# A change to a kernel

A Trainium2 kernel in raw Bass. Each change is traced through the code before it is run; then its result is given, and at the end why.

## The inputs

From the reference program:

~~~python
kernel_name = 'mk_adaln_d1_jaxref_r4_e0b12a'
_drawn_inputs = setup_inputs
def setup_inputs(seed: int=0):
    np.random.seed(seed)
    _w = jnp.asarray
    def _L0_attn_setup():
        import jax, jax.numpy as jnp
        import numpy as np
        key = jax.random.key(seed)
        k1, k2, k3 = jax.random.split(key, 3)
        N, S, D = (8, 512, 256)
        x = jax.random.normal(k1, (N, S, D), dtype=jnp.float32)
        std = np.sqrt(2.0 / D).astype(np.float32)
        w_lhs = jax.random.normal(k2, (1, 1, D), dtype=jnp.float32) * std
        w_rhs = jax.random.normal(k3, (1, 1, D), dtype=jnp.float32) * std
        return {'x': x, 'w_lhs': w_lhs, 'w_rhs': w_rhs}
    _L0_attn_in = _L0_attn_setup()
    def _L0_ffn_setup():
        import jax, jax.numpy as jnp
        import numpy as np
        HIDDEN = 256
        INTER = 1024
        key = jax.random.key(seed)
        k1, k2, k3, k4, k5 = jax.random.split(key, 5)
        hidden_states = jax.random.normal(k1, (4, 512, HIDDEN), dtype=jnp.float32)
        W1 = jax.random.normal(k2, (HIDDEN, INTER), dtype=jnp.float32) * (1.0 / np.sqrt(HIDDEN))
        b1 = jax.random.normal(k3, (INTER,), dtype=jnp.float32) * 0.02
        W2 = jax.random.normal(k4, (INTER, HIDDEN), dtype=jnp.float32) * (1.0 / np.sqrt(INTER))
        b2 = jax.random.normal(k5, (HIDDEN,), dtype=jnp.float32) * 0.02
        return {'hidden_states': hidden_states, 'W1': W1, 'b1': b1, 'W2': W2, 'b2': b2}
    _L0_ffn_in = _L0_ffn_setup()
    _L0_c = _w((lambda *s: np.random.randn(*s).astype(np.float32) * 0.05)(8, 256))
    _L0_wmod = _w((lambda *s: np.random.randn(*s).astype(np.float32) * 0.05)(256, 6 * 256) * 256 ** (-0.5))
    _d = {'L0_attn_x': _L0_attn_in['x'], 'L0_attn_w_lhs': _L0_attn_in['w_lhs'], 'L0_attn_w_rhs': _L0_attn_in['w_rhs'], 'L0_ffn_W1': _L0_ffn_in['W1'], 'L0_ffn_b1': _L0_ffn_in['b1'], 'L0_ffn_W2': _L0_ffn_in['W2'], 'L0_ffn_b2': _L0_ffn_in['b2'], 'L0_c': _L0_c, 'L0_wmod': _L0_wmod}
    _x0 = _d['L0_attn_x']
    _d['L0_attn_x'] = jax.random.normal(jax.random.fold_in(jax.random.key(seed), 1), (8, 1024, 256), dtype=_x0.dtype)
    del _x0
    return _d
def setup_inputs(seed=0):
    import zlib
    import numpy as np
    out = dict(_drawn_inputs(seed))
    spreads = {}
    factors = {'L0_attn_w_lhs': 8.0, 'L0_attn_w_rhs': 8.0, 'L0_ffn_b1': 8.0, 'L0_ffn_b2': 8.0}
    for name, (base, spread) in spreads.items():
        noise = np.random.default_rng([zlib.crc32(name.encode()), seed]).standard_normal(out[name].shape)
        drawn = base * np.exp(spread * noise) if base else spread * noise
        out[name] = jnp.asarray(drawn.astype(out[name].dtype))
    for name, factor in factors.items():
        out[name] = (out[name] * factor).astype(out[name].dtype)
    return out
~~~

## The kernel

This version passes the check below. Parts that the changes do not touch are left out, as marked.

~~~python
from contextlib import ExitStack
import concourse.bass as bass
from concourse import mybir
F32 = mybir.dt.float32
F32R = mybir.dt.float32r
ALU = mybir.AluOpType
ACT = mybir.ActivationFunctionType
P = 128
EPS = 1e-5
STEPS = {
    "pe": """
        F.0- F.1- SC.0 SC.1 SC.2 T2.1- SC.3 SC.4 F.2- SC.5 F.3- F.4- G.0- G.1- SC.6 SC.7 G.2- F.5- G.3- MB.0
# ... lines 13 to 24 left out
    """,
    "pool": """
        N2.1- F.0- F.1- F.2- F.3- XC.0 XC.1 XC.2 F.4- XC.3 F.5- F.6- L1.0+ F.7- F.8- N1.0+ F.9- F.10- F.11-
        F.12- L1.1+ N1.1+ L2.0 F.13- N2.0 F.14- F.15- L2.1
    """,
# ... lines 30 to 63 stand in the diff
    def __init__(self, orders, which, col_base, feature_base):
        suffixes = {"-": "prev", "+": "next"}
        self.steps = {}
        for engine, order in orders.items():
            self.steps[engine] = []
# ... lines 69 to 72 left out
        self.has = which
# ... lines 74 to 86 left out
    def add(name, which, col_base, feature_base, steps=STEPS):
# ... lines 88 to 96 left out
def block_kernel(nc, x, w_lhs, w_rhs, W1, b1, W2, b2, cT, wmod, out):
    NB, ROWS, D = x.shape
    FF = W1.shape[1]
    T = ROWS // P
    DK = D // P
    FT = FF // P
    HR = ROWS // 2
    HT = T // 2
    RING = 3
    VW = D + 2
# ... lines 107 to 110 left out
    PH = phases(NB)
    x_rows = x.rearrange("b (h t p) d -> b h p t d", p=P, h=2)
    out_rows = out.rearrange("b (h t p) d -> b h p t d", p=P, h=2)
    mod_rows = nc.dram_tensor("mod_rows", [NB, 4, D], F32, kind="Internal").ap()
    with ExitStack() as ctx:
        sb = lambda name, shape, dt=F32: ctx.enter_context(nc.sbuf_tensor(name, shape, dt))
        psum = lambda name, shape: ctx.enter_context(nc.psum_tensor(name, shape, F32))
        sem = lambda name: ctx.enter_context(nc.semaphore(name))
        ident = sb("ident", [P, P])
        W1hi, W1lo = sb("W1hi", [P, DK, FF], F32R), sb("W1lo", [P, DK, FF], F32R)
        W2hi, W2lo = sb("W2hi", [P, FT, D], F32R), sb("W2lo", [P, FT, D], F32R)
        b1T, b2T = sb("b1T", [P, FT]), sb("b2T", [P, DK])
# ... lines 123 to 133 stand in the diff
        ln1, ln2 = sb("ln1", [P, HT, D]), sb("ln2", [P, HT, D])
        featT = sb("featT", [P, DK, HR])
        hid = sb("hid", [P, 2, HR])
        hid_hi, hid_lo = sb("hid_hi", [P, RING, HR], F32R), sb("hid_lo", [P, RING, HR], F32R)
        h2hi, h2lo = sb("h2hi", [P, DK, ROWS], F32R), sb("h2lo", [P, DK, ROWS], F32R)
        stats, stats1 = sb("stats", [P, HT, 6]), sb("stats1", [P, HT, 6])
        mv1, nm1, rs1 = sb("mv1", [P, T, 2]), sb("nm1", [P, T]), sb("rs1", [P, T])
        mv2, nm2, rs2 = sb("mv2", [P, T, 2]), sb("nm2", [P, T]), sb("rs2", [P, T])
        var_eps, half_power = sb("var_eps", [P, HT]), sb("half_power", [P, HT])
        row_max = sb("row_max", [P, T])
# ... lines 144 to 151 stand in the diff
        sig1 = hid[:, 1, 64:64 + DK * NB].rearrange("p (k b) -> p k b", b=NB)
        sig2 = hid[:, 1, 128:128 + DK * NB].rearrange("p (k b) -> p k b", b=NB)
        signs = hid[:, 1, 256:256 + 2 * DK * NB].rearrange("p (m k b) -> p m k b", m=2, k=DK)
        mags = hid[:, 1, 320:320 + 2 * DK * NB].rearrange("p (m k b) -> p m k b", m=2, k=DK)
        row_cols = hid[:, 0, 256:256 + NB * 4 * DK]
        by_batch = hid[0:NB * 4 * DK, 0, 384:384 + P]
        score = [psum("score0", [P, ROWS]), psum("score1", [P, ROWS])]
        col = [psum("col0", [P, HR]), psum("col1", [P, HR])]
        acc = psum("acc", [P, 2, 2, D])
        mod_a_ps = score[1][:, 0:2 * DK * NB]
# ... lines 162 to 167 stand in the diff
        mods_stored = sem("mods_stored")
        ln1_in = sem("ln1_in")
        x_in = [sem("x_in0"), sem("x_in1")]
        attn_mod_in, gb_b2_in, gb_in = sem("attn_mod_in"), sem("gb_b2_in"), sem("gb_in")
        stored = [sem("stored0"), sem("stored1")]
        passed = sem("passed")
        const_ready, pool_const = sem("const_ready"), sem("pool_const")
        silu_step, sig_step = sem("silu_step"), sem("sig_step")
        modT_mm, mod_mm, mod_step = sem("modT_mm"), sem("mod_mm"), sem("mod_step")
        row_cols_ready = sem("row_cols_ready")
        modT_ready, mods_ready = sem("modT_ready"), sem("mods_ready")
        w_hi_ready, w_ready = sem("w_hi_ready"), sem("w_ready")
# ... lines 180 to 186 stand in the diff
        ln1_stats, ln1_mv, ln1_eps, ln1_rstd, ln1_done = sem("ln1_stats"), sem("ln1_mv"), sem("ln1_eps"), sem("ln1_rstd"), sem("ln1_done")
        ln2_eps, ln2_rstd, ln2_done = sem("ln2_eps"), sem("ln2_rstd"), sem("ln2_done")
        v_ln, v_hi, v_done = sem("v_ln"), sem("v_hi"), sem("v_done")
        col_done, col_read = sem("col_done"), sem("col_read")
        mod_a_ready, mod_b_ready = sem("mod_a_ready"), sem("mod_b_ready")
        feat_hi, feat_done = sem("feat_hi"), sem("feat_done")
        hid_hi_done, hid_lo_done = sem("hid_hi_done"), sem("hid_lo_done")
        acc_first_done, acc_done, acc_mul, out_done = sem("acc_first_done"), sem("acc_done"), sem("acc_mul"), sem("out_done")
        def wait(eng, semaphore, value):
            if not (isinstance(value, int) and value <= 0):
                eng.wait_ge(semaphore, value)
        def wait_apart(eng, semaphore, value):
            eng.wait_ge(semaphore, value)
            eng.sem_inc(passed, 1)
# ... lines 201 to 207 left out
        block = ctx.enter_context(nc.Block())
        @block.sync
        def _(sp):
            sp.sem_inc(stored[1], 16)
            wmod_rows = wmod.rearrange("(k p) n -> p k n", p=P)
# ... lines 213 to 226 stand in the diff
            def part(b, ph):
                f = b - 1
                if "this" in ph.has:
                    wait(sp, av_read, T * b)
                    sp.dma_start(attn_mod[:].rearrange("p a d -> p (a d)"),
                                 mod_rows[b, 0:2, :].rearrange("a d -> (a d)").partition_broadcast(P)).then_inc(attn_mod_in, 16)
                if "prev" in ph.has:
                    sp.dma_start(gb_all[:], mod_rows[f, 2, :].partition_broadcast(P)).then_inc(gb_in, 16)
                if "this" in ph.has:
                    if ph is not PH["first"]:
# ... lines 237 to 244 stand in the diff
                    sp.dma_start(out_rows[f, 0], x_mlp[:, 0:HT, :]).then_inc(stored[0], 16)
                if "next" in ph.has:
                    sp.wait_ge(col_done, ph.col_base(b) + ph.jobs(COL_JOBS, ("TH", 0)) + DK)
                    sp.dma_start(ln1[:], x_rows[b + 1, 1]).then_inc(ln1_in, 16)
                    sp.wait_ge(xg_done, T // 2 * b + 2)
                    sp.dma_start(x_cur[:, 0:HT, :], x_rows[b + 1, 0]).then_inc(x_in[0], 16)
# ... lines 251 to 263 left out
        def _(pe):
# ... lines 265 to 267 left out
            def modulation_by_feature(parts, modT):
                for n, m in enumerate(parts):
                    for k in range(DK):
                        for kk in range(DK):
                            last = nc.tensor.matmul(modT[:, (n * DK + k) * NB:(n * DK + k + 1) * NB],
# ... lines 273 to 290 stand in the diff
                def second_layer(i):
                    slot, it = i % RING, i % FT
                    pe.wait_ge(hid_hi_done, NF * f + i + 1)
                    if i == 0:
# ... lines 295 to 297 left out
                    for tiles in [range(HT)] if it < FT - 1 else [range(0, 2), range(2, HT)]:
# ... lines 299 to 304 left out
                        for t in tiles:
                            o, lo = acc[:, t // 2, t % 2, :], hid_lo[:, slot, t * P:(t + 1) * P]
                            last = nc.tensor.matmul(o, lo, W2hi[:, it, :], start=False, stop=(it == FT - 1), skip_group_check=True)
                        if tiles[-1] == 1:
                            last.then_inc(acc_first_done, 1)
                    last.then_inc(acc_done, 1)
                for kind, n in ph.steps["pe"]:
# ... lines 312 to 320 stand in the diff
                            pe.wait_ge(sub_done, T * b)
                        else:
                            pe.wait_ge(scores_read, T * b + n - 1)
                        at = first_col[n]
                        for lo_col in range(0, ROWS, HR):
                            start_col = max(at, lo_col)
# ... lines 327 to 337 stand in the diff
                        for i in range(at // P):
                            if i == at // P - 1:
                                pe.wait_ge(scores_read, T * b + i + 1)
                            last = nc.tensor.transpose(score[n % 2][:, i * P:(i + 1) * P], S[:, i, n * P:(n + 1) * P], ident[:])
                        last.then_inc(scores_done, 1)
                    elif kind == "F":
                        half, it = n // FT, n % FT
                        if it == 0:
                            pe.wait_ge(feat_done, features + DK * half)
                        pe.wait_ge(col_read, c - 1)
                        tile, cols = slice(it * P, (it + 1) * P), slice(half * HR, (half + 1) * HR)
                        for kk in range(DK):
                            nc.tensor.matmul(col[cb][:], W1hi[:, kk, tile], h2hi[:, kk, cols], start=(kk == 0), stop=False)
                            nc.tensor.matmul(col[cb][:], W1hi[:, kk, tile], h2lo[:, kk, cols], start=False, stop=False)
                            last = nc.tensor.matmul(col[cb][:], W1lo[:, kk, tile], h2hi[:, kk, cols], start=False, stop=(kk == DK - 1))
# ... lines 353 to 358 stand in the diff
                    elif kind == "MD":
                        pe.wait_ge(row_cols_ready, 1)
# ... lines 361 to 370 stand in the diff
                        for kk in range(DK):
                            wait(pe, col_read, c + kk - 1)
                            for t in range(HT):
                                last = nc.tensor.transpose(col[(cb + kk) % 2][:, t * P:(t + 1) * P], ln[:, t, kk * P:(kk + 1) * P], ident[:])
                            last.then_inc(col_done, 1)
                    elif kind == "MB":
                        if ph is PH["first"]:
                            pe.wait_ge(w_ready, 2)
                        pe.wait_ge(scores_read, T * b + T)
                        for j in range(T):
                            last = nc.tensor.transpose(max_ps[:, j * P:(j + 1) * P], row_max[:, j:j + 1].broadcast_to([P, P]), ident[:])
# ... lines 382 to 397 stand in the diff
            over_batches(pe, part)
        @block.scalar
        def _(act):
            act.wait_ge(c_in, 16)
            nc.scalar.activation(sig, cT_sb, ACT.Exp, scale=-1.0).then_inc(sig_step, 1)
            def part(b, ph):
                f = b - 1
                column, features = ph.col_base(b), ph.feature_base(b)
                for kind, n in ph.steps["act"]:
# ... lines 407 to 409 left out
                    if kind == "F":
# ... lines 411 to 413 left out
                        nc.scalar.activation(hid[:, n % 2, :], col[cb][:], ACT.Relu, bias=b1T[:, n % FT:n % FT + 1]).then_inc(col_read, 1)
                        act.wait_ge(col_read, c + 1)
                        if n >= RING:
                            act.wait_ge(acc_done, NF * f + n - RING + 1)
                        nc.scalar.activation(hid_hi[:, n % RING, :], hid[:, n % 2, :], ACT.Copy).then_inc(hid_hi_done, 1)
                    elif kind in ("TH", "T2"):
# ... lines 420 to 426 stand in the diff
                        for kk in range(DK):
                            act.wait_ge(col_done, c + kk + 1)
                            wait(act, feat_done, q + kk - 1)
                            nc.scalar.activation(featT[:, kk, :], col[(cb + kk) % 2][:], ACT.Identity,
# ... lines 431 to 458 stand in the diff
                        act.wait_ge(sub_done, T * b + n + 1)
# ... lines 460 to 466 stand in the diff
        def _(dve):
            V_ = nc.vector
            V_.memset(half_power[:], -0.5).then_inc(const_ready, 1)
            V_.memset(V[:, :, D:D + 1].bitcast(F32), 1.0)
            V_.memset(V[:, :, D + 1:VW].bitcast(F32), 0.0)
            V_.memset(V[:, :, VW + D:VW + D + 1].bitcast(F32), 1.0)
            V_.memset(V[:, :, VW + D + 1:2 * VW].bitcast(F32), 0.0)
            def silu():
                dve.wait_ge(sig_step, 1)
                V_.tensor_scalar(sig1, sig, 1.0, None, ALU.add).then_inc(sig_step, 1)
                dve.wait_ge(sig_step, 2)
                V_.reciprocal(sig2, sig1).then_inc(sig_step, 1)
                dve.wait_ge(sig_step, 3)
                V_.tensor_tensor(siluT, cT_sb, sig2, ALU.mult).then_inc(silu_step, 1)
            def modulation_by_feature(first, modT):
                modT = modT.rearrange("p (n b) -> p b n", b=NB)
                for n in range(2):
                    V_.tensor_scalar(mod_cols[:, :, (first + n) * DK:(first + n + 1) * DK], modT[:, :, n * DK:(n + 1) * DK],
                                     1.0 - n, None, ALU.add).then_inc(modT_ready, 1)
# ... lines 486 to 503 left out
            def normalise(out_tiles, in_tiles, nm, rs, h, rstd_done, count, done):
                wait_apart(dve, rstd_done, count)
                for t in range(HT):
                    i = h * HT + t
                    last = V_.tensor_scalar(out_tiles[:, t, :], in_tiles[:, t, :], nm[:, i:i + 1], rs[:, i:i + 1], ALU.add, ALU.mult)
                last.then_inc(done, 1)
            def part(b, ph):
                f = b - 1
                features = ph.feature_base(b)
                for kind, n in ph.steps["dve"]:
                    q = features + ph.jobs(FEATURE_JOBS, (kind, n))
# ... lines 515 to 522 stand in the diff
                    elif kind == "SB":
                        tile = S[:, :, n * P:(n + 1) * P]
                        if n % HT == 0:
                            dve.wait_ge(max_done, 2 * b + n // HT + 1)
# ... lines 527 to 533 stand in the diff
                        e, product = T * b + n + 1, av_ps[n % 2][:, 0:D]
                        dve.wait_ge(av_done, e)
                        V_.reciprocal(inv_sum[:], av_ps[n % 2][:, D:D + 1]).then_inc(inv_ready, 1)
                        dve.wait_ge(inv_ready, e)
                        if n == 0:
                            dve.wait_ge(attn_mod_in, 16 * (b + 1))
                        V_.scalar_tensor_tensor(product, product, inv_sum[:], attn_mod[:, 0, :], ALU.mult, ALU.mult).then_inc(av_scaled, 1)
# ... lines 541 to 554 left out
                    elif kind == "L1":
# ... lines 556 to 559 left out
                        else:
                            dve.wait_ge(ln1_in, 16 * (2 * b + n + 1))
                        for t in range(HT):
                            source = x_cur[:, n * HT + t, :] if ph is PH["before"] else ln1[:, t, :]
                            V_.bn_stats(stats1[:, t, :], source).then_inc(ln1_stats, 1)
                        for t in range(HT):
                            wait_apart(dve, ln1_stats, e + t + 1)
# ... lines 567 to 578 stand in the diff
                        for kk in range(DK):
                            dve.wait_ge(feat_hi, q + kk + 1)
# ... lines 581 to 588 stand in the diff
                                V_.tensor_tensor(h2lo[:, kk, cols], featT[:, kk, :], h2hi[:, kk, cols].bitcast(F32),
                                                 ALU.subtract).then_inc(feat_done, 1)
                    elif kind == "OUT":
                        if n == 0:
                            dve.wait_ge(gb_in, 16 * b)
                            dve.wait_ge(xg_done, T // 2 * b)
                        for a in range(2):
                            if a == 0:
                                dve.wait_ge(acc_first_done, 2 * f + n + 1)
                            else:
                                dve.wait_ge(acc_done, NF * f + FT * (n + 1))
                            V_.tensor_tensor(acc[:, a, :, :], acc[:, a, :, :], gb_all[:].unsqueeze(1).broadcast_to([P, 2, D]),
                                             ALU.mult).then_inc(acc_mul, 1)
                            tiles = slice(n * HT + 2 * a, n * HT + 2 * a + 2)
# ... lines 603 to 621 stand in the diff
                    elif kind == "XG":
                        batch = b if n < 2 else f
                        if n in (0, 2):
                            wait(dve, stored[n // 2], 16 * batch if n == 0 else 32 * batch + 16)
                            dve.wait_ge(gb_b2_in, 16 * (batch + 1))
                        V_.tensor_tensor(x_mlp[:, 2 * n:2 * n + 2, :], x_cur[:, 2 * n:2 * n + 2, :],
                                        gb_b2[:].unsqueeze(1).broadcast_to([P, 2, D]), ALU.add).then_inc(xg_done, 1)
            over_batches(dve, part)
        @block.gpsimd
        def _(pool):
# ... lines 632 to 643 left out
            def normalise(out_tiles, in_tiles, nm, rs, h, rstd_done, count, done):
                wait_apart(pool, rstd_done, count)
                for t in range(HT):
                    i = h * HT + t
                    last = G.tensor_scalar(out_tiles[:, t, :], in_tiles[:, t, :], nm[:, i:i + 1], rs[:, i:i + 1], ALU.add, ALU.mult)
                last.then_inc(done, 1)
            def part(b, ph):
                f = b - 1
                for kind, n in ph.steps["pool"]:
                    if kind == "F":
                        pool.wait_ge(hid_hi_done, NF * f + n + 1)
                        G.tensor_tensor(hid_lo[:, n % RING, :], hid[:, n % 2, :], hid_hi[:, n % RING, :].bitcast(F32),
                                        ALU.subtract).then_inc(hid_lo_done, 1)
                    elif kind == "L1":
                        wait_apart(pool, ln1_mv, HT * (2 * b + 3 + n))
                        statistics(mv1, nm1, rs1, n, ln1_eps, ln1_rstd, 2 * b + 3 + n)
# ... lines 660 to 682 stand in the diff
                    elif kind == "VL":
                        pool.wait_ge(x_in[n], 16 * (b + 1))
# ... lines 685 to 691 stand in the diff
                    elif kind == "XC":
# ... lines 693 to 704 stand in the diff
    import concourse.bacc as bacc
    from concourse.bass_utils import run_bass_kernel_spmd
    def by_feature(v):
        return np.ascontiguousarray(np.asarray(v).reshape(-1, P).T)
# ... lines 709 to 725 left out
~~~

## The check

Each version is built for the chip and then run in the instruction-level simulator with its race detector on. The run must end, and the outputs must be finite and agree with the reference within bounds. A version can fail by a data race, a semaphore race, a deadlock, NaN or inf, wrong values, a read of memory that it has not written, or a refusal by the build. The simulator fills memory that was never written with NaN and refuses most reads of bytes that still belong to an earlier tile.

## Change 1, to the kernel above

~~~diff
--- before.py
+++ after.py
@@ -30,34 +30,32 @@
 }
 BEFORE_STEPS = {
     "pe": """
-        TH.0+ TH.1+
+        MA.0+ T0.0+ SA.0+ T0.1+
     """,
     "act": """
-        L1.0+ TH.0+ TH.1+
+        MA.0+ T0.0+ T0.1+
     """,
     "dve": """
-        L1.0+ SI.0+ L1.1+ MA.0+ N1.1+ TH.0+ TH.1+
+        SI.0+ L1.0+ L1.1+ T0.0+ N0.1+ T0.1+
     """,
     "pool": """
-        L1.0+ N1.0+ L1.1+ TH.0+ TH.1+
+        L1.0+ N0.0+ L1.1+
     """,
 }
 FIRST_STEPS = {
     "pe": """
-        SC.0 SC.1 SC.2 MF.0 SC.3 MD.0 SC.4 SC.5 SC.6 SC.7 MB.0 AV.0 AV.1 TH.0+ AV.2 AV.3 AV.4 TH.1+
+        MF.0 SC.0 SC.1 SC.2 MD.0 SC.3 SC.4 SC.5 SC.6 SC.7 MB.0 TH.0+ AV.0 AV.1 AV.2 AV.3 TH.1+ AV.4
         AV.5 T2.0 AV.6 AV.7
     """,
     "act": """
-        WS.0 V.0 V.1 EX.0 SM.0 EX.1 SM.1 EX.2 EX.3 EX.4 SM.2 SM.3 L1.0+ SM.4 EX.5 EX.6 MC.0 SM.5 EX.7 TH.0+
-        SM.6 TH.1+ SM.7 T2.0
+        WS.0 L1.0+ EX.0 EX.1 EX.2 TH.0+ EX.3 MC.0 EX.4 EX.5 TH.1+ EX.6 EX.7 T2.0
     """,
     "dve": """
-        SC.0 SC.1 SC.2 V.0 MF.0 SC.3 GA.0 SC.4 SC.5 SC.6 SC.7 V.1 SB.0 SB.1 SB.2 SB.3 SB.4 L1.0+ SB.5
-        AV.0 SB.6 SB.7 AV.1 AV.2 L1.1+ AV.3 TH.0+ SM.5 AV.4 TH.1+ AV.5 T2.0 AV.6 AV.7 XG.0 XG.1
+        MF.0 SC.0 SC.1 SC.2 GA.0 SC.3 SC.4 L1.0+ SC.5 SC.6 SC.7 SB.0 SB.1 SB.2 TH.0+ SB.3 AV.0 L1.1+ SB.4
+        AV.1 SB.5 AV.2 SB.6 AV.3 SB.7 TH.1+ AV.4 AV.5 T2.0 AV.6 AV.7 XG.0 XG.1
     """,
     "pool": """
-        VL.0 WS.0 VL.1 XC.0 XC.1 XC.2 XC.3 SM.0 SM.1 L1.0+ N1.0+ SM.2 SM.3 SM.4 L1.1+ N1.1+ L2.0 N2.0 SM.6
-        SM.7 L2.1
+        WS.0 L1.0+ N1.0+ XC.0 XC.1 XC.2 XC.3 L1.1+ N1.1+ L2.0 N2.0 L2.1
     """,
 }
 class Phase:
@@ -123,11 +121,18 @@
         wl, wr = sb("wl", [P, DK]), sb("wr", [P, DK])
         mod_cols = sb("mod_cols", [P, NB, 4 * DK])
         mod_a, mod_b = sb("mod_a", [P, 2 * DK]), sb("mod_b", [P, 2 * DK])
+        mod_l, mod_r = sb("mod_l", [P, 2 * DK]), sb("mod_r", [P, 2 * DK])
         attn_mod, gb_b2, gb_all = sb("attn_mod", [P, 2, D]), sb("gb_b2", [P, D]), sb("gb_all", [P, D])
         S = sb("S", [P, T, ROWS])
+        with nc.sbuf_tensor("W1_sb", [P, DK, FF], F32) as W1_sb, nc.sbuf_tensor("W2_sb", [P, FT, D], F32) as W2_sb:
+            pass
         Phi, Plo = sb("Phi", [P, RING, T, P], F32R), sb("Plo", [P, RING, T, P], F32R)
+        with nc.sbuf_tensor("L_first", [P, DK, ROWS], F32) as L_first, nc.sbuf_tensor("R_first", [P, DK, ROWS], F32) as R_first:
+            pass
         Lhi, Llo = sb("Lhi", [P, DK, ROWS], F32R), sb("Llo", [P, DK, ROWS], F32R)
         Rhi, Rlo = sb("Rhi", [P, DK, ROWS], F32R), sb("Rlo", [P, DK, ROWS], F32R)
+        with nc.sbuf_tensor("V_unsplit", [P, T, 2 * VW], F32) as V_unsplit:
+            V_first = V_unsplit[:, :, VW:2 * VW]
         V = sb("V", [P, T, 2 * VW], F32R)
         x_cur = sb("x_cur", [P, T, D])
         x_mlp = sb("x_mlp", [P, T, D])
@@ -144,8 +149,6 @@
         inv_sum = sb("inv_sum", [P, 1])
         wmod_a = S[:, 7, :].rearrange("p (k n) -> p k n", k=DK)
         wmod_b = x_mlp[:].rearrange("p (k m) d -> p k (m d)", k=DK)
-        W1_sb = S[:, 3:5, :]
-        W2_sb = S[:, 5:7, :].rearrange("p a (i d) -> p (a i) d", d=D)
         cT_sb = hid[:, 0, 0:DK * NB].rearrange("p (k b) -> p k b", b=NB)
         siluT = hid[:, 0, 64:64 + DK * NB].rearrange("p (k b) -> p k b", b=NB)
         sig = hid[:, 1, 0:DK * NB].rearrange("p (k b) -> p k b", b=NB)
@@ -162,6 +165,7 @@
         mod_b_ps = acc[:, 0, 0, 0:4 * DK * NB]
         by_batch_ps = acc[0:NB * 4 * DK, 1, 0, 0:P]
         max_ps = score[1]
+        featT_ps = [[col[0][:], col[1][:]], [acc[:, kk, :, :].rearrange("p a d -> p (a d)") for kk in range(DK)]]
         av_ps = [score[0][:, 0:VW], score[0][:, HR:HR + VW]]
         c_in, small_in = sem("c_in"), sem("small_in")
         wmod_a_in, wmod_b_in, w_in = sem("wmod_a_in"), sem("wmod_b_in"), sem("w_in")
@@ -180,7 +184,9 @@
         scores_done, scores_read = sem("scores_done"), sem("scores_read")
         max_done = sem("max_done")
         sub_done, exp_done, phi_done, plo_done = sem("sub_done"), sem("exp_done"), sem("phi_done"), sem("plo_done")
-        plo_pool_done, rhi_done = sem("plo_pool_done"), sem("rhi_done")
+        v_first = [sem("v_first0"), sem("v_first1")]
+        featT_done, l_ready, r_ready = sem("featT_done"), sem("l_ready"), sem("r_ready")
+        mod_l_ready, mod_r_ready = sem("mod_l_ready"), sem("mod_r_ready")
         av_done, av_read, inv_ready = sem("av_done"), sem("av_read"), sem("inv_ready")
         av_scaled, x2_stats, x2_mv = sem("av_scaled"), sem("x2_stats"), sem("x2_mv")
         xc_done, xg_done = sem("xc_done"), sem("xg_done")
@@ -213,14 +219,15 @@
             sp.dma_start(cT_sb, cT.rearrange("(k p) b -> p k b", p=P)).then_inc(c_in, 16)
             sp.dma_start(x_cur[:, 0:HT, :], x_rows[0, 0]).then_inc(x_in[0], 16)
             sp.dma_start(wmod_a, wmod_rows[:, :, 0:2 * D]).then_inc(wmod_a_in, 16)
+            sp.dma_start(x_cur[:, HT:T, :], x_rows[0, 1]).then_inc(x_in[1], 16)
             sp.dma_start(wl[:], w_lhs).then_inc(small_in, 16)
             sp.dma_start(wr[:], w_rhs).then_inc(small_in, 16)
-            sp.dma_start(x_cur[:, HT:T, :], x_rows[0, 1]).then_inc(x_in[1], 16)
             sp.dma_start(wmod_b, wmod_rows[:, :, 2 * D:6 * D]).then_inc(wmod_b_in, 16)
             sp.dma_start(b1T[:], b1).then_inc(small_in, 16)
             sp.dma_start(b2T[:], b2).then_inc(small_in, 16)
-            sp.dma_start(W1_sb, W1.rearrange("(k p) n -> p k n", p=P)).then_inc(w_in, 16)
-            sp.dma_start(W2_sb, W2.rearrange("(i p) d -> p i d", p=P)).then_inc(w_in, 16)
+            sp.dma_start(W1_sb[:], W1.rearrange("(k p) n -> p k n", p=P)).then_inc(w_in, 16)
+            sp.dma_start(W2_sb[:], W2.rearrange("(i p) d -> p i d", p=P)).then_inc(w_in, 16)
+            sp.dma_start(ln1[:], x_rows[1, 0]).then_inc(ln1_in, 16)
             sp.wait_ge(mods_ready, 1)
             sp.dma_start(mod_rows.rearrange("b a (k c) -> (b a k) c", c=P), by_batch).then_inc(mods_stored, 16)
             sp.wait_ge(mods_stored, 16)
@@ -237,8 +244,8 @@
                         sp.wait_ge(xg_done, T // 2 * b)
                         sp.dma_start(x_cur[:, HT:T, :], x_rows[b, 1]).then_inc(x_in[1], 16)
                     sp.dma_start(gb_b2[:], mod_rows[b, 3, :].partition_broadcast(P)).then_inc(gb_b2_in, 16)
-                if "next" in ph.has:
-                    sp.wait_ge(v_done, 2 * b + 2)
+                if "next" in ph.has and ph is not PH["first"]:
+                    sp.wait_ge(v_done, 2 * b)
                     sp.dma_start(ln1[:], x_rows[b + 1, 0]).then_inc(ln1_in, 16)
                 if "prev" in ph.has:
                     sp.wait_ge(out_done, 4 * f + 2)
@@ -273,18 +280,9 @@
                                                     wmod_part(kk, m, k * P, P), siluT[:, kk, :],
                                                     start=(kk == 0), stop=(kk == DK - 1))
                 last.then_inc(modT_mm, 1)
-            pe.wait_ge(silu_step, 1)
-            pe.wait_ge(wmod_a_in, 16)
-            modulation_by_feature((1, 0), mod_a_ps)
-            pool_lo = [n for kind, n in PH["first"].steps["pool"] if kind == "SM"]
-            dve_lo = [n for n in range(T) if n not in pool_lo]
-            def wait_lo(ph, b, n):
-                if ph is not PH["first"]:
-                    pe.wait_ge(plo_done, T * (b - 1) + len(dve_lo) + n + 1)
-                elif n in pool_lo:
-                    pe.wait_ge(plo_pool_done, pool_lo.index(n) + 1)
-                else:
-                    pe.wait_ge(plo_done, dve_lo.index(n) + 1)
+            def keep_busy(count):
+                for _ in range(count):
+                    nc.tensor.matmul(score[0][:, 0:P], ident[:], ident[:], start=True, stop=True)
             def part(b, ph):
                 f = b - 1
                 column, features = ph.col_base(b), ph.feature_base(b)
@@ -312,9 +310,12 @@
                     c = column + ph.jobs(COL_JOBS, (kind, n))
                     cb = ph.jobs(COL_JOBS, (kind, n)) % 2
                     if kind == "SC":
-                        if n == 0:
-                            pe.wait_ge(feat_done, features - DK if ph is PH["first"] else features)
-                            wait(pe, av_read, T * b)
+                        if ph is PH["first"] and n == 0:
+                            pe.wait_ge(l_ready, 2 * DK)
+                            pe.wait_ge(r_ready, 2 * DK)
+                        elif n == 0:
+                            pe.wait_ge(feat_done, features)
+                            pe.wait_ge(av_read, T * b)
                         elif ph is PH["first"] and n == 1:
                             pe.wait_ge(modT_ready, 2)
                         elif n == 1:
@@ -327,11 +328,14 @@
                             width = lo_col + HR - start_col
                             if width <= 0:
                                 continue
-                            if ph is PH["first"] and n == 0 and lo_col > 0:
-                                pe.wait_ge(feat_done, features)
+                            if ph is PH["first"] and n == 0 and lo_col == 0:
+                                continue
                             o = score[n % 2][:, start_col:lo_col + HR]
                             tile, cols = slice(n * P, (n + 1) * P), slice(start_col, lo_col + HR)
                             for kk in range(DK):
+                                if ph is PH["first"]:
+                                    last = nc.tensor.matmul(o, L_first[:, kk, tile], R_first[:, kk, cols], start=(kk == 0), stop=(kk == DK - 1))
+                                    continue
                                 nc.tensor.matmul(o, Lhi[:, kk, tile], Rhi[:, kk, cols], start=(kk == 0), stop=False)
                                 nc.tensor.matmul(o, Lhi[:, kk, tile], Rlo[:, kk, cols], start=False, stop=False)
                                 last = nc.tensor.matmul(o, Llo[:, kk, tile], Rhi[:, kk, cols], start=False, stop=(kk == DK - 1))
@@ -353,6 +357,26 @@
                         last.then_inc(col_done, 1)
                     elif kind == "G":
                         second_layer(n)
+                    elif kind == "MA":
+                        pe.wait_ge(pool_const, 2)
+                        keep_busy(12)
+                        pe.wait_ge(silu_step, 1)
+                        pe.wait_ge(wmod_a_in, 16)
+                        modulation_by_feature((1, 0), mod_a_ps)
+                        keep_busy(4)
+                    elif kind == "T0":
+                        pe.wait_ge(v_first[n], HT)
+                        for kk in range(DK):
+                            for t in range(HT):
+                                last = nc.tensor.transpose(featT_ps[n][kk][:, t * P:(t + 1) * P], V_first[:, n * HT + t, kk * P:(kk + 1) * P], ident[:])
+                            last.then_inc(featT_done, 1)
+                        if n == 0:
+                            keep_busy(6)
+                    elif kind == "SA":
+                        pe.wait_ge(l_ready, DK)
+                        pe.wait_ge(r_ready, DK)
+                        for kk in range(DK):
+                            nc.tensor.matmul(score[0][:, 0:HR], L_first[:, kk, 0:P], R_first[:, kk, 0:HR], start=(kk == 0), stop=(kk == DK - 1))
                     elif kind == "MF":
                         pe.wait_ge(wmod_b_in, 16)
                         modulation_by_feature((4, 3, 2, 5), mod_b_ps)
@@ -361,10 +385,8 @@
                         nc.tensor.transpose(by_batch_ps, row_cols, ident[:]).then_inc(mod_mm, 1)
                     elif kind in ("TH", "T2"):
                         if kind == "TH":
-                            pe.wait_ge(ln1_done, 2 * (b + 1) + n + 1)
-                            ln = ln2 if ph is PH["before"] and n == 1 else ln1
-                            if ph is PH["before"] and n == 0:
-                                pe.wait_ge(pool_const, 2)
+                            pe.wait_ge(ln1_done, 2 * b + n + 1)
+                            ln = ln1
                         else:
                             pe.wait_ge(ln2_done, 2 * (b if n == 0 else f) + n + 1)
                             ln = ln2
@@ -382,16 +404,22 @@
                             if j % HT == HT - 1:
                                 last.then_inc(max_done, 1)
                     elif kind == "AV":
-                        pe.wait_ge(phi_done, T * b + n + 1)
-                        if n == 0:
-                            pe.wait_ge(v_done, 2 * b + 2)
                         if n >= 2:
                             pe.wait_ge(av_read, T * b + n - 1)
                         slot, o = n % RING, av_ps[n % 2]
+                        if ph is PH["first"]:
+                            pe.wait_ge(exp_done, n + 1)
+                            for t in range(T):
+                                last = nc.tensor.matmul(o, S[:, t, n * P:(n + 1) * P], V_first[:, t, :], start=(t == 0), stop=(t == T - 1))
+                            last.then_inc(av_done, 1)
+                            continue
+                        pe.wait_ge(phi_done, T * (b - 1) + n + 1)
+                        if n == 0:
+                            pe.wait_ge(v_done, 2 * b)
                         for t in range(T):
                             nc.tensor.matmul(o, Phi[:, slot, t, :], V[:, t, 0:VW], start=(t == 0), stop=False)
                             nc.tensor.matmul(o[:, 0:D], Phi[:, slot, t, :], V[:, t, VW:VW + D], start=False, stop=False)
-                        wait_lo(ph, b, n)
+                        pe.wait_ge(plo_done, T * (b - 1) + n + 1)
                         for t in range(T):
                             last = nc.tensor.matmul(o, Plo[:, slot, t, :], V[:, t, VW:2 * VW], start=False, stop=(t == T - 1))
                         last.then_inc(av_done, 1)
@@ -420,7 +448,7 @@
                         half = n
                         mod = mod_a if kind == "TH" else mod_b
                         if kind == "TH":
-                            act.wait_ge(mod_a_ready, b + 2)
+                            act.wait_ge(mod_a_ready, b + 1)
                         else:
                             act.wait_ge(mod_b_ready, (b if n == 0 else f) + 1)
                         cols = slice(half * HR, (half + 1) * HR)
@@ -431,28 +459,40 @@
                                                  scale=mod[:, kk:kk + 1], bias=mod[:, DK + kk:DK + kk + 1]).then_inc(col_read, 1)
                             act.wait_ge(col_read, c + kk + 1)
                             if kind == "TH":
-                                last = nc.scalar.activation(Lhi[:, kk, cols], featT[:, kk, :], ACT.Copy, scale=wl[:, kk:kk + 1])
-                                if ph is not PH["before"]:
-                                    last = nc.scalar.activation(Rhi[:, kk, cols], featT[:, kk, :], ACT.Copy, scale=wr[:, kk:kk + 1])
-                                last.then_inc(feat_hi, 1)
+                                nc.scalar.activation(Lhi[:, kk, cols], featT[:, kk, :], ACT.Copy, scale=wl[:, kk:kk + 1])
+                                nc.scalar.activation(Rhi[:, kk, cols], featT[:, kk, :], ACT.Copy, scale=wr[:, kk:kk + 1]).then_inc(feat_hi, 1)
                             else:
                                 nc.scalar.activation(h2hi[:, kk, cols], featT[:, kk, :], ACT.Copy).then_inc(feat_hi, 1)
                     elif kind == "WS":
                         act.wait_ge(w_in, 32)
-                        nc.scalar.activation(W1hi[:], W1_sb, ACT.Copy).then_inc(w_hi_ready, 1)
-                        nc.scalar.activation(W2hi[:], W2_sb, ACT.Copy).then_inc(w_hi_ready, 1)
+                        nc.scalar.activation(W1hi[:], W1_sb[:], ACT.Copy).then_inc(w_hi_ready, 1)
+                        nc.scalar.activation(W2hi[:], W2_sb[:], ACT.Copy).then_inc(w_hi_ready, 1)
                     elif kind == "L1" and n == 0:
-                        if ph is PH["before"]:
-                            act.wait_ge(modT_ready, 2)
-                            act.wait_ge(small_in, 64)
                         nc.scalar.activation(mod_a[:], mod_cols[:, b + 1, 0:2 * DK], ACT.Copy).then_inc(mod_a_ready, 1)
+                    elif kind == "MA":
+                        act.wait_ge(modT_mm, 1)
+                        modT = mod_a_ps.rearrange("p (n b) -> p b n", b=NB)
+                        nc.scalar.activation(mod_cols[:, :, 0:DK], modT[:, :, 0:DK], ACT.Identity, bias=1.0).then_inc(modT_ready, 1)
+                        nc.scalar.activation(mod_cols[:, :, DK:2 * DK], modT[:, :, DK:2 * DK], ACT.Copy).then_inc(modT_ready, 1)
+                        act.wait_ge(modT_ready, 2)
+                        act.wait_ge(small_in, 64)
+                        for kk in range(DK):
+                            nc.scalar.activation(mod_l[:, kk::DK], mod_cols[:, 0, kk:2 * DK:DK], ACT.Copy, scale=wl[:, kk:kk + 1]).then_inc(mod_l_ready, 1)
+                    elif kind == "T0":
+                        cols = slice(n * HR, (n + 1) * HR)
+                        if n == 0:
+                            act.wait_ge(mod_l_ready, DK)
+                        for kk in range(DK):
+                            act.wait_ge(featT_done, n * DK + kk + 1)
+                            nc.scalar.activation(L_first[:, kk, cols], featT_ps[n][kk], ACT.Identity,
+                                                 scale=mod_l[:, kk:kk + 1], bias=mod_l[:, DK + kk:DK + kk + 1]).then_inc(l_ready, 1)
                     elif kind == "MC":
                         if ph is PH["first"]:
                             act.wait_ge(modT_ready, 4)
                         nc.scalar.activation(mod_b[:], mod_cols[:, b, 2 * DK:4 * DK], ACT.Copy).then_inc(mod_b_ready, 1)
                     elif kind == "V":
-                        act.wait_ge(v_ln, HT * (2 * b + n + 1))
-                        wait(act, av_done, T * b)
+                        act.wait_ge(v_ln, HT * (2 * b + n - 1))
+                        act.wait_ge(av_done, T * b)
                         nc.scalar.activation(V[:, n * HT:(n + 1) * HT, VW:VW + D], ln1[:], ACT.Copy).then_inc(v_hi, 1)
                     elif kind == "EX":
                         tile = S[:, :, n * P:(n + 1) * P]
@@ -460,7 +500,7 @@
                         nc.scalar.activation(tile, tile, ACT.Exp).then_inc(exp_done, 1)
                     elif kind == "SM":
                         act.wait_ge(exp_done, T * b + n + 1)
-                        wait(act, av_done, T * b + max(n - RING + 1, 0))
+                        act.wait_ge(av_done, T * b + max(n - RING + 1, 0))
                         nc.scalar.activation(Phi[:, n % RING, :, :], S[:, :, n * P:(n + 1) * P], ACT.Copy).then_inc(phi_done, 1)
             over_batches(act, part)
         @block.vector
@@ -515,8 +555,6 @@
                     if kind == "SC":
                         if ph is PH["first"] and n == 7:
                             dve.wait_ge(modT_mm, 1)
-                        if ph is PH["first"] and n in (3, 5):
-                            dve.wait_ge(w_ready, 1 if n == 3 else 2)
                         dve.wait_ge(scores_done, T * b + n + 1)
                         V_.tensor_scalar(S[:, n, :], score[n % 2][:], 1.0, None, ALU.mult, ALU.max,
                                          accum_out=row_max[:, n:n + 1]).then_inc(scores_read, 1)
@@ -527,7 +565,7 @@
                         most = max_ps[:, n * P:(n + 1) * P].unsqueeze(1).broadcast_to([P, T, P])
                         V_.tensor_tensor(tile, tile, most, ALU.subtract).then_inc(sub_done, 1)
                     elif kind == "SM":
-                        dve.wait_ge(phi_done, T * b + n + 1)
+                        dve.wait_ge(phi_done, T * (b - 1) + n + 1)
                         V_.tensor_tensor(Plo[:, n % RING, :, :], S[:, :, n * P:(n + 1) * P],
                                          Phi[:, n % RING, :, :].bitcast(F32), ALU.subtract).then_inc(plo_done, 1)
                     elif kind == "AV":
@@ -567,12 +605,25 @@
                             V_.bn_aggr(mv1[:, n * HT + t, :], stats1[:, t, :]).then_inc(ln1_mv, 1)
                     elif kind == "SI":
                         silu()
-                    elif kind == "MA":
-                        dve.wait_ge(modT_mm, 1)
-                        modulation_by_feature(0, mod_a_ps)
+                    elif kind == "N0":
+                        dve.wait_ge(ln1_rstd, n + 1)
+                        for i in range(n * HT, (n + 1) * HT):
+                            V_.tensor_scalar(V_first[:, i, 0:D], x_cur[:, i, :], mv1[:, i, 0:1], rs1[:, i:i + 1], ALU.subtract, ALU.mult).then_inc(v_first[n], 1)
+                    elif kind == "T0":
+                        cols = slice(n * HR, (n + 1) * HR)
+                        if n == 0:
+                            dve.wait_ge(modT_ready, 2)
+                            dve.wait_ge(small_in, 64)
+                            V_.tensor_tensor(mod_r[:].rearrange("p (n k) -> p n k", k=DK), mod_cols[:, 0, 0:2 * DK].rearrange("p (n k) -> p n k", k=DK),
+                                             wr[:].unsqueeze(1).broadcast_to([P, 2, DK]), ALU.mult).then_inc(mod_r_ready, 1)
+                            dve.wait_ge(mod_r_ready, 1)
+                        for kk in range(DK):
+                            dve.wait_ge(featT_done, n * DK + kk + 1)
+                            V_.tensor_scalar(R_first[:, kk, cols], featT_ps[n][kk], mod_r[:, kk:kk + 1], mod_r[:, DK + kk:DK + kk + 1],
+                                             ALU.mult, ALU.add).then_inc(r_ready, 1)
                     elif kind == "V":
                         tiles = slice(n * HT, (n + 1) * HT)
-                        dve.wait_ge(v_hi, 2 * b + n + 1)
+                        dve.wait_ge(v_hi, 2 * b + n - 1)
                         V_.tensor_tensor(V[:, tiles, 0:D], ln1[:], V[:, tiles, VW:VW + D].bitcast(F32), ALU.subtract).then_inc(v_done, 1)
                     elif kind in ("TH", "T2"):
                         cols = slice(n * HR, (n + 1) * HR)
@@ -581,8 +632,6 @@
                             if kind == "TH":
                                 V_.scalar_tensor_tensor(Llo[:, kk, cols], featT[:, kk, :], wl[:, kk:kk + 1],
                                                         Lhi[:, kk, cols].bitcast(F32), ALU.mult, ALU.subtract)
-                                if ph is PH["before"]:
-                                    dve.wait_ge(rhi_done, n * DK + kk + 1)
                                 V_.scalar_tensor_tensor(Rlo[:, kk, cols], featT[:, kk, :], wr[:, kk:kk + 1],
                                                         Rhi[:, kk, cols].bitcast(F32), ALU.mult, ALU.subtract).then_inc(feat_done, 1)
                             else:
@@ -603,19 +652,13 @@
                             dve.wait_ge(acc_mul, 4 * f + 2 * n + a + 1)
                             V_.tensor_tensor(x_mlp[:, tiles, :], acc[:, a, :, :], x_mlp[:, tiles, :], ALU.add).then_inc(out_done, 1)
                     elif kind == "N1":
-                        if ph is PH["before"]:
-                            if n == 1:
-                                dve.wait_ge(ln1_done, 1)
-                            out_tiles, in_tiles = (ln1, ln2)[n], x_cur[:, n * HT:(n + 1) * HT, :]
-                        else:
-                            out_tiles = in_tiles = ln1
-                        normalise(out_tiles, in_tiles, nm1, rs1, n, ln1_rstd, 2 * b + 3 + n, ln1_done)
+                        normalise(ln1, ln1, nm1, rs1, n, ln1_rstd, 2 * b + 3 + n, ln1_done)
                     elif kind == "VL":
                         dve.wait_ge(x_in[n], 16 * (b + 1))
                         if n == 0:
                             wait_apart(dve, feat_done, ph.feature_base(b))
                         else:
-                            wait_apart(dve, v_done, 2 * b + 1)
+                            wait_apart(dve, v_done, 2 * b - 1)
                         for t in range(HT):
                             i = n * HT + t
                             V_.tensor_scalar(ln1[:, t, :], x_cur[:, i, :], nm1[:, i:i + 1], rs1[:, i:i + 1], ALU.add, ALU.mult).then_inc(v_ln, 1)
@@ -660,23 +703,16 @@
                     elif kind == "L2":
                         wait_apart(pool, x2_mv, T * b + HT * (n + 1))
                         statistics(mv2, nm2, rs2, n, ln2_eps, ln2_rstd, 2 * b + n + 1)
-                    elif kind == "TH":
-                        pool.wait_ge(small_in, 64)
-                        for kk in range(DK):
-                            pool.wait_ge(col_read, n * DK + kk + 1)
-                            G.tensor_scalar(Rhi[:, kk, n * HR:(n + 1) * HR], featT[:, kk, :], wr[:, kk:kk + 1], 0.0, ALU.mult, ALU.add).then_inc(rhi_done, 1)
+                    elif kind == "N0":
+                        pool.wait_ge(ln1_rstd, n + 1)
+                        for i in range(n * HT, (n + 1) * HT):
+                            G.tensor_scalar(V_first[:, i, 0:D], x_cur[:, i, :], mv1[:, i, 0:1], rs1[:, i:i + 1], ALU.subtract, ALU.mult).then_inc(v_first[n], 1)
                     elif kind == "WS":
-                        for i, (lo, hi, both) in enumerate(((W1lo, W1hi, W1_sb), (W2lo, W2hi, W2_sb))):
+                        for i, (lo, hi, both) in enumerate(((W1lo, W1hi, W1_sb[:]), (W2lo, W2hi, W2_sb[:]))):
                             pool.wait_ge(w_hi_ready, i + 1)
                             G.tensor_tensor(lo[:], both, hi[:].bitcast(F32), ALU.subtract).then_inc(w_ready, 1)
                     elif kind == "N1":
-                        if ph is PH["before"]:
-                            if n == 1:
-                                pool.wait_ge(ln1_done, 1)
-                            out_tiles, in_tiles = (ln1, ln2)[n], x_cur[:, n * HT:(n + 1) * HT, :]
-                        else:
-                            out_tiles = in_tiles = ln1
-                        normalise(out_tiles, in_tiles, nm1, rs1, n, ln1_rstd, 2 * b + 3 + n, ln1_done)
+                        normalise(ln1, ln1, nm1, rs1, n, ln1_rstd, 2 * b + 3 + n, ln1_done)
                     elif kind == "N2":
                         batch = b if n == 0 else f
                         normalise(ln2, x_cur[:, n * HT:(n + 1) * HT, :], nm2, rs2, n, ln2_rstd, 2 * batch + n + 1, ln2_done)
@@ -685,7 +721,7 @@
                         if n == 0:
                             wait_apart(pool, feat_done, ph.feature_base(b))
                         else:
-                            wait_apart(pool, v_done, 2 * b + 1)
+                            wait_apart(pool, v_done, 2 * b - 1)
                         for t in range(HT):
                             i = n * HT + t
                             G.tensor_scalar(ln1[:, t, :], x_cur[:, i, :], nm1[:, i:i + 1], rs1[:, i:i + 1], ALU.add, ALU.mult).then_inc(v_ln, 1)
@@ -693,12 +729,11 @@
                         if n == 0:
                             pool.wait_ge(attn_mod_in, 16 * (b + 1))
                         pair = x_cur[:, 2 * n:2 * n + 2, :]
-                        pool.wait_ge(v_ln, HT * (2 * b + n // 2 + 1))
+                        if ph is PH["first"]:
+                            pool.wait_ge(v_first[n // 2], HT)
+                        else:
+                            pool.wait_ge(v_ln, HT * (2 * b + n // 2 - 1))
                         G.tensor_tensor(pair, pair, attn_mod[:, 1:2, :].broadcast_to([P, 2, D]), ALU.add).then_inc(xc_done, 1)
-                    elif kind == "SM":
-                        pool.wait_ge(phi_done, T * b + n + 1)
-                        G.tensor_tensor(Plo[:, n % RING, :, :], S[:, :, n * P:(n + 1) * P],
-                                        Phi[:, n % RING, :, :].bitcast(F32), ALU.subtract).then_inc(plo_pool_done, 1)
             over_batches(pool, part)
 def kernel(L0_attn_x, L0_attn_w_lhs, L0_attn_w_rhs, L0_ffn_W1, L0_ffn_b1, L0_ffn_W2, L0_ffn_b2, L0_c, L0_wmod):
     import numpy as np
~~~

### Trace

1. Hunks in order.
   - Step tables: "before" loses TH and N1 and gains T0, SA, N0, with MA moved from DVE to PE and ACT. "first" loses V, SM and VL, and `MF.0` moves to the head of the PE and DVE lists.
   - Buffers: adds mod_l and mod_r. W1_sb/W2_sb lie over Phi/Plo, L_first/R_first over Lhi/Llo, V_first over the second half of V.
   - PSUM: `featT_ps` names col[0], col[1] for half 0 and acc[:, 0], acc[:, 1] for half 1.
   - Semaphores: adds v_first, featT_done, l_ready, r_ready, mod_l_ready, mod_r_ready. Drops plo_pool_done and rhi_done.
   - SP: x half 1 is loaded earlier, ln1 for batch 1 is preloaded, and the v_done wait is shifted.
   - PE: adds keep_busy, MA, T0, SA. SC and AV get plain F32 forms in "first".
   - ACT, DVE, Pool: handlers for MA, T0 and N0, with v_ln, v_hi, v_done, phi_done and plo_done counts rebased by one batch.

2. Do the overlaid SBUF tensors fit and stay apart in time? W1_sb is 2*1024*4 = 8 KiB and W2_sb is 8 KiB. Phi and Plo are 3*8*128*4 = 12 KiB each, so 16 KiB lies over 24 KiB. "first" has no SM, so Phi's first write is in the next phase. PE `MB.0` does `pe.wait_ge(w_ready, 2)`, and the later scores, subtraction and exponentials that precede SM descend from it. The weight reads are finished by then.

3. L_first covers Lhi and R_first covers Llo, 8 KiB each. TH.0+ on ACT writes Lhi after `act.wait_ge(col_done, c + kk + 1)`, from PE transposes issued after SC.7. The Trainium skill's TensorE page states that matmuls complete in program order, so the SC reads are over. DVE's Llo write follows feat_hi, so it is behind the same point.

4. V_first is V columns VW to 2*VW. Who writes its two tail columns? The memsets of `V[:, :, VW + D:VW + D + 1]` and the following column write those bytes, on DVE, but through V, not through V_first. AV.0 waits `exp_done` 1, which follows `sub_done` from DVE's later SB.0. The next batch's V overwrite has `act.wait_ge(av_done, T * b)`, 8 at b = 1, after all eight AV groups.

5. N0 values: `ln1_rstd` counts at b = -1 are 2*(-1)+3+n = 1 and 2, matching `n + 1`. N0.0 makes four increments of v_first[0] on Pool and N0.1 four of v_first[1] on DVE. T0.n waits HT = 4. Each semaphore has one incrementing engine. XC.0 waits v_first[0] at 4, and XC.2 waits v_first[1] at 4, so x_cur has been read by N0 before it is changed.

6. Batch-shifted counts: V at b = 1, n = 0 waits v_ln 4*(2+0-1) = 4 and v_hi 1. VL.1 waits v_done 1. SP's ln1 load waits v_done 2*b = 2. SM on DVE waits phi_done 8*0+n+1. All fit a count that starts one batch late. The ln1 preload gives ln1_in 16 for first's L1.0, and the TH.0 load gives 32 for L1.1. col_base and feature_base are computed in left-out lines; the verdict does not rest on them.

7. Modulation: ACT MA waits modT_mm 1 and makes modT_ready 2. DVE T0.0 waits 2 before DVE's MF adds its own two, so the early wait cannot be met by the wrong increments. mod_l is read after mod_l_ready 2 and mod_r after mod_r_ready 1. ACT's `bias=1.0` is an immediate, which the Trainium skill allows for ACTIVATE.

8. The scores: keep_busy writes score[0][:, 0:P]. The six after T0.0 precede SA.0, and T0.1 adds none for n = 1, so SA's 512 columns survive. SC.0 skips lo_col 0 and fills columns 512 to 1023 after l_ready 4 and r_ready 4.

9. T0.0 in PSUM: PE transposes into col[0], then increments featT_done to 1, and col[1] takes it to 2. ACT and DVE each wait 1 and then 2. The next writer of col is TH.0+, behind SC.0's waits for l_ready 4 and r_ready 4. Those waits cover the write after read. ACT and DVE do read the same bank with only featT_done before both, and nothing orders the two. The PSUM page of the Trainium skill counts two engines reading one bank and quadrant together as a collision.

10. T0.1 in PSUM: kk = 0 goes to `acc[:, 0, :, :]`, 2*256*4 = 2 KiB, one whole bank. kk = 1 goes to acc[:, 1]. featT_done becomes 3 and 4. ACT reads acc[:, 0] into L_first (l_ready 3), and DVE reads it into R_first (r_ready 3).

11. What does PE do next? The "before" list ends with T0.1, and the "first" list opens `MF.0 SC.0`. MF reads:
   `pe.wait_ge(wmod_b_in, 16)`
   `modulation_by_feature((4, 3, 2, 5), mod_b_ps)`
   with `mod_b_ps = acc[:, 0, 0, 0:4 * DK * NB]`, 64 columns of that same bank. The first matmul, n = 0, k = 0, writes columns 0 to 7 with start=True.

12. Is there any order between ACT's and DVE's reads of acc[:, 0] and that write? The waits for l_ready 4 and r_ready 4 stand in SC.0, after MF.0 in PE's list. SA.0 waits only for l_ready 2 and r_ready 2, which half 0 fills. wmod_b_in comes from a DMA into x_mlp that SP issues with no wait on ACT or DVE. The printed loop of modulation_by_feature has no wait. featT_done orders PE before the readers, not the readers before PE's next write. A write after read is open, with both ACT and DVE. over_batches is left out; nothing printed suggests it waits.

13. Does the old code's cover still apply? MF.0 stood after SC.2 and acc had no earlier reader, so no wait was needed then. The new use of acc makes it necessary, and moving MF.0 ahead of SC.0 removed the cover that SC.0's waits would have given. On an unlucky schedule the overwritten columns would also spoil L_first or R_first for tokens 512 to 575.

14. Remaining places: MD's by_batch_ps in acc[:, 1] comes after SC.2, hence after l_ready and r_ready 4, so it is covered. DVE's MF read waits for PE. No wait was found without an increment, so no hang appears.

15. Weighing: the forecast is a data race on acc bank 0, PE's MF.0 matmuls against the T0.1 reads by ACT and DVE, unordered whatever the timing. The paired ACT and DVE reads of one bank are a second, lesser conflict of the same class. Wrong values would only follow from the first on some schedules.

Verdict before the run: it fails with a data race (chance of passing: 10 in 100).

### Result

The version failed with a data race.

~~~text
PsumBankConflict: PSUM bank conflict (core 0): Activation READ(col0) and the earlier DVE READ(col0) both use PSUM bank 4, partitions 0-31, and nothing orders them: the earlier instruction is DVE instruction #26 and engine Activation is only synchronized with DVE instructions through #16.
Prior Instruction I-3069 : DVE TensorScalarPtr wait:S[featT_done]>=1 out=[dt.float32@R_first_set:[[2048, 128], [1, 512]]] in=[dt.float32@col0_set:[[512, 128], [1, 512]], dt.float32@mod_r_set:[[4, 128], [1, 1]], dt.float32@mod_r_set+2:[[4, 128], [1, 1]]] op0=AluOpType.mult reverse0=False op1=AluOpType.add reverse1=False apply_transpose=False is_tensor_scalar_addr=False is_scalar_tensor_tensor=False is_tensor_tensor_scan=False negate_second_output=False  update:S[r_ready]++1
Current Instruction I-2372 : ACT Activation wait:S[featT_done]>=1 out=[dt.float32@L_first_set:[[2048, 128], [1, 512]]] in=[dt.float32@col0_set:[[512, 128], [1, 512]], dt.float32@mod_l_set+2:[[4, 128], [1, 1]], dt.float32@mod_l_set:[[4, 128], [1, 1]], 0] func=ActivationFunctionType.Identity  update:S[l_ready]++1
~~~

## Why change 1 failed

Another version passed the same check. Against the failing version (the hunks that bear on the fault; 3 others are left out):

~~~diff
--- before.py
+++ after.py
@@ -165,7 +165,7 @@
         mod_b_ps = acc[:, 0, 0, 0:4 * DK * NB]
         by_batch_ps = acc[0:NB * 4 * DK, 1, 0, 0:P]
         max_ps = score[1]
-        featT_ps = [[col[0][:], col[1][:]], [acc[:, kk, :, :].rearrange("p a d -> p (a d)") for kk in range(DK)]]
+        featT_ps = [[acc[:, kk, :, :].rearrange("p a d -> p (a d)") for kk in range(DK)], [col[0][:], col[1][:]]]
         av_ps = [score[0][:, 0:VW], score[0][:, HR:HR + VW]]
         c_in, small_in = sem("c_in"), sem("small_in")
         wmod_a_in, wmod_b_in, w_in = sem("wmod_a_in"), sem("wmod_b_in"), sem("w_in")
@@ -484,6 +484,8 @@
                             act.wait_ge(mod_l_ready, DK)
                         for kk in range(DK):
                             act.wait_ge(featT_done, n * DK + kk + 1)
+                            if kk == 1:
+                                act.wait_ge(r_ready, n * DK + 1)
                             nc.scalar.activation(L_first[:, kk, cols], featT_ps[n][kk], ACT.Identity,
                                                  scale=mod_l[:, kk:kk + 1], bias=mod_l[:, DK + kk:DK + kk + 1]).then_inc(l_ready, 1)
                     elif kind == "MC":
@@ -617,8 +617,10 @@
                             V_.tensor_tensor(mod_r[:].rearrange("p (n k) -> p n k", k=DK), mod_cols[:, 0, 0:2 * DK].rearrange("p (n k) -> p n k", k=DK),
                                              wr[:].unsqueeze(1).broadcast_to([P, 2, DK]), ALU.mult).then_inc(mod_r_ready, 1)
                             dve.wait_ge(mod_r_ready, 1)
-                        for kk in range(DK):
+                        for kk in (1, 0):
                             dve.wait_ge(featT_done, n * DK + kk + 1)
+                            if kk == 0:
+                                dve.wait_ge(l_ready, n * DK + 1)
                             V_.tensor_scalar(R_first[:, kk, cols], featT_ps[n][kk], mod_r[:, kk:kk + 1], mod_r[:, DK + kk:DK + kk + 1],
                                              ALU.mult, ALU.add).then_inc(r_ready, 1)
                     elif kind == "V":
~~~

The message reports the first trip of T0.0. PE's `last.then_inc(featT_done, 1)` takes the semaphore to 1 when col[0] is transposed. ACT's Identity into L_first and DVE's tensor_scalar into R_first both wait only for `featT_done, n * DK + kk + 1` = 1, and both loops take kk = 0 first, so both read col0 (bank 4) with no order between them. The rule, from the message and the PSUM skill page: two engines may not access one bank and quadrant together, reads against reads included.

The repair runs DVE `for kk in (1, 0)`. ACT reads kk 0 while DVE reads kk 1; ACT's kk 1 then waits `r_ready, n * DK + 1`, and DVE's kk 0 waits `l_ready, n * DK + 1`. The two engines swap banks only after each other's first read, which cures the conflict. The PSUM page measured ScalarE-read against VectorE-read raising PSUM_COLLISION with wrong data on trn2, so a chip would be exposed whenever the reads overlap.

The repair also exchanges the halves in `featT_ps`, so acc serves half 0, and SA.0's waits for l_ready 2 and r_ready 2 now stand before MF.0. That removes the trace's other race, which no message names.

The trace in hindsight. The forecast was right, but the trace ranked the wrong pair first. Step 9 found the reported pair ("nothing orders the two"); step 15 called it "a second, lesser conflict" and put MF.0 on acc ahead. In program order col0 is met earlier. The passing version lacks the MF.0 race, since acc now holds half 0. The result leaves that race itself not run.

To carry over. When one PE increment releases two engines to read the same PSUM bank, look for an order between the two readers, since read against read conflicts too; and when several conflicts are open, rank them by which instructions come first.
